# A change to a kernel

A Trainium2 kernel in raw Bass. Each change is traced through the code before it is run; then its result is given, and at the end why.

## The inputs

The reference program's inputs, by name, type and shape:

~~~text
L0_attn_a_x: float32 [4, 1024, 256]
L0_attn_a_q_w: float32 [256, 256]
L0_attn_a_q_b: float32 [256]
L0_attn_a_k_w: float32 [256, 256]
L0_attn_a_k_b: float32 [256]
L0_attn_a_v_w: float32 [256, 256]
L0_attn_a_v_b: float32 [256]
L0_attn_a_o_w: float32 [256, 256]
L0_attn_a_o_b: float32 [256]
L0_attn_b_Wq: float32 [256, 256]
L0_attn_b_bq: float32 [256]
L0_attn_b_Wk: float32 [256, 256]
L0_attn_b_bk: float32 [256]
L0_attn_b_Wv: float32 [256, 256]
L0_attn_b_bv: float32 [256]
L0_attn_b_Wo: float32 [256, 256]
L0_attn_b_bo: float32 [256]
L0_ffn_sw1: float32 [2, 256, 176]
L0_ffn_sb1: float32 [2, 176]
L0_ffn_sw2: float32 [2, 176, 256]
L0_ffn_sb2: float32 [2, 256]
L0_ffn_rw1: float32 [32, 256, 176]
L0_ffn_rb1: float32 [32, 176]
L0_ffn_rw2: float32 [32, 176, 256]
L0_ffn_rb2: float32 [32, 256]
L0_ffn_router_w: float32 [256, 32]
L0_ffn_router_b: float32 [32]
~~~

## The kernel

This version passes the check below. Parts that the changes do not touch are left out, as marked.

~~~python
from contextlib import ExitStack
import numpy as np
import concourse.bass as bass
from concourse import mybir
F32 = mybir.dt.float32
F32R = mybir.dt.float32r
BF16 = mybir.dt.bfloat16
U32 = mybir.dt.uint32
ALU = mybir.AluOpType
ACT = mybir.ActivationFunctionType
AX = mybir.AxisListType
ds = bass.ds
P = 128
B, T, D = 4, 1024, 256
H, HD = 16, 16
NL = 2
NTOK = B * T
NT = NTOK // P
BLK = 512
NBLK = NTOK // BLK
TPB = BLK // P
KD = D // P
EPS = 1e-5
NEG = -(2.0 ** 100)
NE, NSH, TOPK, HID = 32, 2, 6, 176
NCS = 3
HIDS = NCS * P
HC = HID // 2
HB = 97
TT, TJ = 384, 3
NTILE = 96
RW = 320
ID = D + NE
TRASH = TT
REG0 = TRASH + TOPK * P
STRIDE = NTOK + TT
NROWS = REG0 + NE * STRIDE
ROUTE = (("base", NE), ("trash", 8), ("ids", NT))
# ... lines 39 to 45 stand in the diff
NQB = T // P
SROWS = 68
NPHASE = 5
ENGINES = 5
def max_jobs():
    jobs = []
    for i in range(NQB):
        first = 0
        if i >= 4:
            jobs += [(i, 0, BLK, [h]) for h in range(HG)]
            first = BLK
# ... lines 57 to 61 left out
    at = 0
# ... lines 63 to 77 left out
def route_task(b, k):
    if b == B - 1:
        return out_task(NU - 1, 1) + 1 + k
    stage = 0 if k < 8 else 1 if k < 11 else 2 if k < 14 else 3
    u = 4 * b + 4 + stage
    return step_at(u) + (NJ + 2 if u < NU - 1 else 1) + k - (0, 8, 11, 14)[stage]
# ... lines 84 to 88 left out
MAX_JOBS = max_jobs()
SLOTS = exp_slots()
NJ, NS = len(MAX_JOBS), len(SLOTS)
# ... lines 92 to 97 left out
def task_bank(n):
    return JOB_BANKS[n % 3]
PRODUCTS = ((0, 0), (0, 1), (1, 0))
Q_SCALE = HD ** -0.5
def build(nc, a, out):
    qks = nc.dram_tensor("qks_scratch", (2, 2, NU, 64, T), F32, kind="Internal").ap()
    vds = nc.dram_tensor("v_scratch", (NU, P, NQB, HG * 32), F32, kind="Internal").ap()
    xd = nc.dram_tensor("x_scratch", (NTOK, D), F32, kind="Internal").ap()
# ... lines 106 to 113 stand in the diff
        def sb(name, shape, dt):
            return ctx.enter_context(nc.sbuf_tensor(name, shape, dt))
        def sem(name):
            return ctx.enter_context(nc.semaphore(name))
        split = sb("split", [P, 30720], F32R)
# ... lines 119 to 126 left out
        xs = split[:, 16384:20480].rearrange("p (r k s t) -> p r k s t", r=2, k=KD, s=2)
        w1s = split[:, 20480:22016].rearrange("p (c k s n) -> p c k s n", c=NCS, k=KD, s=2)
        w2s = split[:, 22016:23552].rearrange("p (c s n) -> p c s n", c=NCS, s=2)
        rws = split[:, 27904:28032].rearrange("p (s k e) -> p s k e", s=2, k=KD)
        xr = split[:, 28032:30080].rearrange("p (k s t) -> p k s t", k=KD, s=2)
        w2raw = split[0:W2ROWS, 0:NE * W2].bitcast(F32)
# ... lines 133 to 137 left out
        xb = x[:, 0:2048].rearrange("p (r t d) -> p r t d", r=2, t=TPB)
        mT = x[:, 2048:4096].rearrange("p (r k t) -> p r k t", r=2, k=KD)
# ... lines 140 to 146 stand in the diff
        statb = x[:, 7272:7320].rearrange("p (t s) -> p t s", s=6)
        svb = x[:, 7320:7400].rearrange("p (s t) -> p s t", s=10)
        msum, msumt = x[:, 7400:7432], x[:, 7448:7480]
# ... lines 150 to 156 stand in the diff
        hf = x[:, 2880:4416].rearrange("p (r c t) -> p r c t", r=2, c=2)
        ye = x[:, 4416:6720].rearrange("p (r j d) -> p r j d", r=3, j=TJ)
        work = sb("work", [P, 12288], F32)
# ... lines 160 to 163 left out
        vst = work[:, 2048:6144].rearrange("p (r t h c) -> p r t h c", r=2, t=TPB, h=H)
        vf = work[:, 6144:8192].rearrange("p (r f t) -> p r f t", r=2, f=2)
# ... lines 166 to 178 stand in the diff
        small = sb("small", [P, 600], F32)
# ... lines 180 to 186 left out
        b1 = small[:, 216:216 + NCS]
        b1h = small[:, 220:220 + NCS]
        bo = small[:, 272:528]
        ident = sb("ident", [P, P], F32)
        identb = sb("identb", [P, P], BF16)
        maskq = sb("maskq", [P, P], BF16)
        maskk = sb("maskk", [P, P], BF16)
# ... lines 194 to 205 stand in the diff
        s_x = [sem(f"x_loaded{q}") for q in range(4)]
# ... lines 207 to 220 left out
        s_st, s_pe, s_pv = sem("scoresT_ready"), sem("exp_done"), sem("values_done")
        s_mj, s_mr = sem("task_ready"), sem("task_done")
# ... lines 223 to 226 left out
        s_xbl, s_xps = sem("x_block_loaded"), sem("x_block_stored")
        s_xnb, s_xts = sem("rows_normalised"), [sem(f"xT_stored{r}") for r in range(2)]
        s_le, s_ee, s_sel, s_ms = (sem("logits_shifted"), sem("logits_exp"), sem("selection_ready"),
                                   sem("selection_counted"))
        s_raw = [sem(f"shared_raw_loaded{r}") for r in range(3)]
        s_wh, s_wl = sem("shared_hi_done"), sem("shared_lo_done")
        s_m2, s_y0 = sem("chunk_summed"), sem("first_half_summed")
        s_h, s_r, s_hg, s_hi, s_lo = (sem("hidden_ready"), sem("relu_done"),
                                      sem("gated_done"), sem("hidden_hi_done"), sem("hidden_lo_done"))
# ... lines 236 to 245 stand in the diff
        s_wr1, s_wr2 = sem("expert_w1_loaded"), sem("expert_w2_loaded")
# ... lines 247 to 256 left out
        s_ye, s_yt, s_ya = sem("out_copied"), sem("outT_ready"), sem("out_added")
# ... lines 258 to 263 left out
        def apart(e):
            e.sem_inc(s_apart, 1)
        def phase_end(e, L, n):
            apart(e)
            e.drain().then_inc(s_phase, 1)
            e.wait_ge(s_phase, (L * NPHASE + n + 1) * ENGINES)
            apart(e)
        @block.sync
        def _(sp):
# ... lines 273 to 276 left out
            sp.dma_start(ident[:, :], a["ident"]).then_inc(s_const, 16)
# ... lines 278 to 284 stand in the diff
                             a["zeros"].unsqueeze(1).broadcast_to([P, TJ, D])).then_inc(s_init, 16)
            with sp.Fori(0, NL) as L:
# ... lines 287 to 289 left out
                sp.dma_start(bo, a["bo"][ds(L, 1)].partition_broadcast(P).rearrange("p o d -> p (o d)")).then_inc(s_bo, 16)
# ... lines 291 to 346 left out
                def load_x_blocks(b):
                    for r in range(2):
                        at = (b * 2 + r) * BLK
                        sp.dma_start(xb[:, r], xd[at:at + BLK].rearrange("(t p) d -> p t d", p=P)).then_inc(s_xbl, 16)
                def store_x_blocks(b):
                    sp.wait_ge(s_mr, TASKS + route_task(b, 7) + 1 + 3)
                    apart(sp)
                    for r in range(2):
                        at = (b * 2 + r) * BLK
                        sp.dma_start(acc[0][at:at + BLK].rearrange("(t p) d -> p t d", p=P), xb[:, r]).then_inc(s_xps, 16)
                def store_xT(b, r):
# ... lines 358 to 363 stand in the diff
                    load_stack(r, r)
# ... lines 365 to 367 left out
                for u in range(NU):
                    if u < NU - 1:
                        load_neg_max(u + 1)
# ... lines 371 to 379 stand in the diff
# ... lines 380 to 382 left out
                        sp.dma_start(rb, a["rb"].partition_broadcast(P).rearrange("p o e -> p (o e)")).then_inc(s_rtc, 16)
# ... lines 384 to 390 left out
                    if u % 4 == 3:
                        if u > 3:
                            sp.wait_ge(s_xps, (L * NBLK + u // 4 * 2) * 16)
# ... lines 394 to 477 stand in the diff
                def load_tile(i, j):
                    t, r, G = i * 6 + j, j % 3, L * NTILE + i * 6 + j
                    e = sp.value_load(tab[0:1, ds(t * 2, 1)], min_val=0, max_val=NE - 1)
                    at = sp.value_load(tab[0:1, ds(t * 2 + 1, 1)], min_val=0, max_val=NROWS - TT)
# ... lines 482 to 508 left out
        def _(dve):
# ... lines 510 to 519 left out
            def link(ins):
                chain[0] += 1
                ins.then_inc(s_chain, 1)
# ... lines 523 to 541 left out
            with dve.Fori(0, NL) as L:
# ... lines 543 to 657 left out
                def merge_batch(b):
# ... lines 659 to 674 left out
                    dve.wait_ge(s_mr, TASKS + route_task(b, 7) + 1 + 3)
# ... lines 676 to 680 left out
                    row_var(statb, svb)
# ... lines 682 to 693 stand in the diff
                    if b or r:
                        q = 1 - r
                        dve.wait_ge(s_xts[q], (L * B + b + r) * 16)
                        apart(dve)
                    for k in range(KD):
                        n = route_task(b, 8 + 3 * r + k)
                        dve.wait_ge(s_mj, TASKS + n + 1)
                        link(v.tensor_copy(xr[:, k, 0, :], ps[:, task_bank(n), :]))
                        linked()
                        v.tensor_tensor(xr[:, k, 1, :], ps[:, task_bank(n), :], xr[:, k, 0, :].bitcast(F32),
                                        ALU.subtract).then_inc(s_mr, 1)
                def logits(b, r):
                    n = route_task(b, 10 + 3 * r)
                    dve.wait_ge(s_mj, TASKS + n + 1)
                    v.tensor_tensor(lgt[:, r * TPB:(r + 1) * TPB, :],
                                    ps[:, task_bank(n), 0:TPB * NE].rearrange("p (t e) -> p t e", e=NE),
                                    rb.unsqueeze(1).broadcast_to([P, TPB, NE]), ALU.add).then_inc(s_mr, 1)
# ... lines 711 to 748 left out
                def place_rows(b):
                    n = route_task(b, 14)
                    dve.wait_ge(s_mj, TASKS + n + 1)
                    v.tensor_tensor(cand[:, :, 0:NE], ps[:, task_bank(n), 0:8 * NE].rearrange("p (t e) -> p t e", e=NE),
                                    base.unsqueeze(1).broadcast_to([P, 8, NE]), ALU.add).then_inc(s_mr, 1)
# ... lines 754 to 757 left out
                    for t in range(8):
# ... lines 759 to 772 stand in the diff
# ... lines 773 to 778 left out
                    v.tensor_copy(msumb, msum).then_inc(s_ms, 1)
                def route_step(u):
# ... lines 781 to 790 left out
                    elif stage == 2:
                        normalise_rows(b, 1)
                        router_input(b, 1)
                        logits(b, 1)
                        shift_logits(b)
# ... lines 796 to 801 stand in the diff
                for u in range(NU - 1):
# ... lines 803 to 809 left out
# ... lines 810 to 825 stand in the diff
                    link(v.tensor_reduce(m_e, grid, AX.X, ALU.add))
                    linked()
                    square = tmp.rearrange("p (e f) -> p e f", f=NE)
                    link(v.tensor_tensor(square, lincl.rearrange("p (e f) -> p e f", f=NE),
                                         m_e.unsqueeze(1).broadcast_to([P, NE, NE]), ALU.mult))
# ... lines 831 to 842 stand in the diff
                    link(v.tensor_scalar(m_e, m_e, tau_rows, None, ALU.add))
                    linked()
                    link(v.tensor_tensor(m_e, m_e, in_e, ALU.mult))
# ... lines 846 to 894 stand in the diff
                apart(dve)
                def tile_front(i, j):
                    i, j = (i + 1, 0) if j == 6 else (i, j)
                    t, r3, r, G = i * 6 + j, j % 3, j % 2, L * NTILE + i * 6 + j
                    e = dve.value_load(tab[0:1, ds(t * 2, 1)], min_val=0, max_val=NE - 1)
                    dve.wait_ge(s_th, G * 2 + 2)
                    apart(dve)
                    v.tensor_copy(w1e[:, r, 0, :], w1raw[:, ds(e * W1, W1)]).then_inc(s_wp, 1)
# ... lines 903 to 961 left out
        def _(act):
# ... lines 963 to 970 left out
            with act.Fori(0, NL) as L:
                def root(k, sv):
                    act.wait_ge(s_var, k + 1)
                    c.activation(sv[:, 6], sv[:, 5], ACT.Sqrt).then_inc(s_sd, 1)
# ... lines 975 to 1008 left out
                def router_exp(b):
                    act.wait_ge(s_le, L * B + b + 1)
                    c.activation(rep[:, :, 0:NE], lgt, ACT.Exp).then_inc(s_ee, 1)
                def step(u):
                    U = L * NU + u
                    for s, (qt, kb, w) in enumerate(SLOTS):
                        act.wait_ge(s_pv, U * NS + s + 1)
                        for h in range(2):
                            act.wait_ge(s_st, (U * NS + s) * 2 + h + 1)
# ... lines 1018 to 1023 left out
                        if s == 2 and u > 4 and u % 4 == 3:
                            router_exp(u // 4 - 1)
                    evacuate(u, 1)
# ... lines 1027 to 1035 stand in the diff
                    for f in range(KD):
                        if f == 0:
                            act.wait_ge(s_y0, Y + 1)
# ... lines 1039 to 1057 stand in the diff
                    r, G = j % 2, L * NTILE + i * 6 + j
# ... lines 1059 to 1108 left out
        def _(pool):
# ... lines 1110 to 1114 left out
            with pool.Fori(0, NL) as L:
# ... lines 1116 to 1142 left out
                with pool.Fori(0, NT) as t:
                    xt = x[:, ds(t * D, D)]
                    p.tensor_tensor(xt, xt, bo, ALU.add).then_inc(s_bod, 1)
                def dispatch(b):
                    pool.wait_ge(s_pos, L * B + b + 1)
                    apart(pool)
# ... lines 1149 to 1165 stand in the diff
                pool.wait_ge(s_ones, L * 2 + 1)
# ... lines 1167 to 1188 left out
        def _(pe):
# ... lines 1190 to 1199 left out
            with pe.Fori(0, NL) as L:
# ... lines 1201 to 1240 left out
                def task_free(n):
                    pe.wait_ge(s_mr, TASKS + n + 1)
# ... lines 1243 to 1299 left out
                def merge_transpose(b, r):
                    pe.wait_ge(s_mr, TASKS + out_task(4 * b + 3, 1) + 1 + 3)
                    for k in range(KD):
                        n = route_task(b, 2 * r + k)
                        task_free(n)
                        apart(pe)
                        for j in range(TPB):
                            last = tr(ps[:, task_bank(n), j * P:j * P + P], attn[:, b * KD + k, TPB * r + j, :],
                                      ident[:, :])
                        last.then_inc(s_mj, 1)
                def merge_product(b, r, h):
# ... lines 1311 to 1321 left out
                    last.then_inc(s_mj, 1)
                def router_input(b, r):
                    pe.wait_ge(s_xnb, L * NBLK + b * 2 + r + 1)
                    for k in range(KD):
                        n = route_task(b, 8 + 3 * r + k)
# ... lines 1327 to 1333 stand in the diff
                    pe.wait_ge(s_mr, TASKS + route_task(b, 9 + 3 * r) + 1 + 3)
                    task_free(n)
                    for j in range(TPB):
                        for e, (ws, xp) in enumerate(PRODUCTS):
                            for k in range(KD):
                                last = mm(ps[:, task_bank(n), j * NE:j * NE + NE], xr[:, k, xp, j * P:j * P + P],
                                          rws[:, ws, k, :], start=j == 0 and e == 0 and k == 0,
                                          stop=e == 2 and k == KD - 1, skip_group_check=True)
                    last.then_inc(s_mj, 1)
                def ranks(b):
# ... lines 1344 to 1409 left out
# ... lines 1410 to 1429 stand in the diff
                        pe.wait_ge(s_xsl[blk % 2], (L * (NBLK // 2) + blk // 2 + 1) * 16)
                    pe.wait_ge(s_r, Q + 1)
                    apart(pe)
                    for e, (ws, xp) in enumerate(PRODUCTS):
                        for k in range(KD):
                            last = mm(ps[:, (blk * NCS + c) % 2, :], w1s[:, c, k, ws, :], xs[:, blk % 2, k, xp, :],
                                      start=e == 0 and k == 0, stop=e == 2 and k == KD - 1)
                    last.then_inc(s_h, 1)
                def summed(blk, c):
                    Y = L * NBLK + blk
                    pe.wait_ge(s_lo, Y * NCS + c + 1 + 3)
# ... lines 1441 to 1449 left out
                def transpose_shared(blk, f):
                    Y = L * NBLK + blk
                    pe.wait_ge(s_ye, (Y + 1) * KD + KD)
                    pe.wait_ge(s_ya, Y * 2 + f + 1)
                    for j in range(2):
                        for k in range(KD):
# ... lines 1456 to 1478 stand in the diff
                def tile_transpose(i, j):
# ... lines 1480 to 1534 left out
                phase_end(pe, L, 3)
                phase_end(pe, L, 4)
_SHAPES = dict(
    x=(B, T, D), wqkv=(NL, 3, D, D), bqkv=(NL, P, 6), wo=(NL, D, D), bo=(NL, D),
    rw=(D, NE), rb=(1, NE), w1=(D, HIDS), w2=(HIDS, D), b1=(P, NCS),
    w1r=(NE, P, W1), w2r=(NE, W2ROWS, W2), b1r=(NE, HC, 2), route=(P, sum(n for _, n in ROUTE)),
    table=(P, sum(n for _, n in TABLE)), pads=(TT, RW), zeros=(P, D),
    rows=(NL, 2, SROWS - 48, T), ident=(P, P), masks=(4, P, P))
def arrays(i):
# ... lines 1544 to 1549 left out
    bias = np.stack([np.stack([i[A + "k_b"], i[A + "q_b"], i[A + "v_b"]]),
# ... lines 1551 to 1555 left out
    w1 = np.zeros((D, HIDS), f)
    w2 = np.zeros((HIDS, D), f)
    b1 = np.zeros((HIDS,), f)
    m = NSH * HID
    w1[:, :m] = i[F + "sw1"].transpose(1, 0, 2).reshape(D, m)
    w2[:m] = i[F + "sw2"].reshape(m, D)
    b1[:m] = i[F + "sb1"].reshape(m)
    b1[m:m + NSH], w2[m:m + NSH] = 1.0, i[F + "sb2"]
    r["w1"], r["w2"], r["b1"] = w1, w2, b1.reshape(NCS, P).T
    r["w1r"] = i[F + "rw1"].reshape(NE, KD, P, HID).transpose(0, 2, 1, 3).reshape(NE, P, W1)
    w2r = np.zeros((NE, W2ROWS, W2), f)
    w2r[:, HB - 1, :D] = i[F + "rb2"]
    w2r[:, :HC] = i[F + "rw2"].reshape(NE, 2, HC, D).transpose(0, 2, 1, 3).reshape(NE, HC, W2)
# ... lines 1569 to 1576 stand in the diff
    pads = np.zeros((TT, RW), f)
# ... lines 1578 to 1581 left out
    rows = np.zeros((NL, 2, SROWS - 48, T), f)
    rows[0, 0, 16], rows[0, 0, 17] = -t, 1.0
    rows[0, 1, 16], rows[0, 1, 17] = 1.0, t
# ... lines 1585 to 1601 left out
~~~

## The check

Each version is built for the chip and then run in the instruction-level simulator with its race detector on. The run must end, and the outputs must be finite and agree with the reference within bounds. A version can fail by a data race, a semaphore race, a deadlock, NaN or inf, wrong values, a read of memory that it has not written, or a refusal by the build. The simulator fills memory that was never written with NaN and refuses most reads of bytes that still belong to an earlier tile. The race detector takes semaphore waits and drains, with what follows from them, as order. Queue order serves between TensorE's matmuls and transposes, except in the row-tile case below; on another engine it does not order a compute instruction's write after an earlier compute instruction's read, whatever the distance. It also counts as data races, when nothing orders them, two engines on one PSUM bank and 32-partition quadrant, reads included; two matmuls from different row tiles of one tiling mode into one bank and quadrant; and two Pool instructions in which different Q7 cores both read or both write the same 16 partitions, the cores being counted from each operand's start partition. A wait on an engine's compute instruction covers its earlier compute instructions. Most reads of SBUF or PSUM bytes last written under another tensor's name are refused, padding included.

## Change 1, to the kernel above

~~~diff
--- before.py
+++ after.py
@@ -39,7 +39,7 @@
 TABLE = (("lincl", NE * NE), ("thr", 11), ("tau", 1), ("tau_rows", 1))
 W1, W2 = KD * HID, 2 * D
 W2ROWS = 112
-EARLY = 11
+EARLY = 17
 UPB = T // BLK
 HG = 4
 NU = B * H // HG
@@ -106,8 +106,8 @@
     xtd = nc.dram_tensor("xT_scratch", (NBLK, P, XB), F32, kind="Internal").ap()
     rows = nc.dram_tensor("expert_rows", (NROWS, RW), F32, kind="Internal").ap()
     acc = [nc.dram_tensor(f"expert_sum{i}", (NTOK + TT, D), F32, kind="Internal").ap() for i in range(2)]
+    w2d = nc.dram_tensor("w2_scratch", (NE, W2ROWS, W2), F32, kind="Internal").ap()
     tabd = nc.dram_tensor("tile_table_scratch", (P, 2), U32, kind="Internal").ap()
-    w2d = nc.dram_tensor("w2_scratch", (NE, W2ROWS, W2), F32, kind="Internal").ap()
     rows_scratch = nc.dram_tensor("rows_scratch", (NL, 2, SROWS - 48, T), F32, kind="Internal").ap()
     ctx = ExitStack()
     with ctx:
@@ -140,7 +140,8 @@
         lgt = x[:, 3072:3328].rearrange("p (t e) -> p t e", e=NE)
         prb = x[:, 3328:3600].rearrange("p (t e) -> p t e", e=NE + 2)
         rep = x[:, 3600:3872].rearrange("p (t e) -> p t e", e=NE + 2)
-        rowb = x[:, 4096:6656].rearrange("p (r t w) -> p r t w", r=2, t=TPB)
+        rowb = [x[:, 4096:6656].rearrange("p (r t w) -> p r t w", r=2, t=TPB)] * (B - 1) + [
+            x[:, 4096:6656].rearrange("p (r t w) -> p r t w", r=2, t=TPB)]
         wo = x[:, 6656:7168]
         rb, route = x[:, 7168:7200], x[:, 7200:7272]
         base, trash, ids = (route[:, i:j] for _, i, j in columns(ROUTE))
@@ -150,7 +151,7 @@
         msumb = x[:, 7432:7448].bitcast(BF16)
         sel = x[:, 7480:7608].bitcast(BF16).rearrange("p (t e) -> p t e", e=NE)
         top = x[:, 7608:7672].rearrange("p (t e) -> p t e", e=8)
-        posu = x[:, 7672:7736].bitcast(U32)
+        posu = [x[:, 7672:7736].bitcast(U32)] * (B - 1) + [x[:, 8072:8136].bitcast(U32)]
         mx8, sm8 = x[:, 7736:7744], x[:, 7744:7752]
         cand = x[:, 7752:8072].rearrange("p (t e) -> p t e", e=NE + 8)
         xrow = x[:, 0:2880].rearrange("p (r j w) -> p r j w", r=3, j=TJ)
@@ -166,13 +167,13 @@
         mask32 = work[:, 0:4 * P].rearrange("p (m k) -> p m k", m=4)
         rwraw = work[:, 512:576].rearrange("p (k e) -> p k e", k=KD)
         wraw = work[:, 10240:11776].rearrange("p (m k n) -> p m k n", m=3, k=KD)
-        table = work[:, 4032:5069]
+        table = work[:, 10752:11789]
         lincl, thr, tau, tau_rows = (table[:, i:j] for _, i, j in columns(TABLE))
-        tmp = work[:, 5072:6096]
-        xs32 = work[:, 6144:8192].rearrange("p (r t) -> p r t", r=2)
-        raw = work[:, 8192:9728].rearrange("p (r n) -> p r n", r=3)
+        tmp = x[:, 0:1024]
+        ysum = work[:, 6144:8192].rearrange("p (r t) -> p r t", r=2)
+        hbuf = work[:, 8192:9728].rearrange("p (r t) -> p r t", r=3)
         ysb = work[:, 9728:10752].rearrange("p (f t) -> p f t", f=KD)
-        hbuf = work[:, 10752:12288].rearrange("p (r t) -> p r t", r=3)
+        raw = work[:, 0:1536].rearrange("p (r n) -> p r n", r=3)
         w1raw = work[:, 0:NE * W1]
         osb = sb("osb", [P, BLK], F32)
         sv = work[:, 11968:12288].rearrange("p (s t) -> p s t", s=10)
@@ -194,12 +195,13 @@
         trib = sb("trib", [P, P], BF16)
         oneb = sb("oneb", [P, P], BF16)
         cnt, m_e, c_e, st_e, le_e, in_e = (osb[:, NE * i:NE * i + NE] for i in range(6))
+        rend = osb[:, 480:512]
         tabf = osb[:, 192:194]
         b1e = osb[:, 194:200].rearrange("p (r c) -> p r c", r=3)
         gsel = osb[:, 200:218].rearrange("p (r j) -> p r j", r=6)
         tab = osb[0:1, 224:480].bitcast(U32)
         route_u = sb("route_u32", [P, 52], U32)
-        tab2, prow = route_u[:, 0:2], route_u[:, 2:2 + NE]
+        tab2 = route_u[:, 0:2]
         idx = route_u[:, 34:52].rearrange("p (r j) -> p r j", r=6)
         ps = ctx.enter_context(nc.psum_tensor("ps", [P, 8, BLK], F32))
         s_const, s_phase = sem("const_loaded"), sem("phase_done")
@@ -236,10 +238,9 @@
         s_init, s_b1h = sem("scratch_initialised"), sem("shared_bias_halved")
         s_pos = sem("row_indices_ready")
         s_tab, s_tst, s_tld = sem("tile_table_ready"), sem("tile_table_stored"), sem("tile_table_loaded")
-        s_pad, s_zb, s_tc = sem("pad_rows_stored"), sem("second_sum_cleared"), sem("table_constants_loaded")
+        s_pad, s_tc = sem("pad_rows_stored"), sem("table_constants_loaded")
         s_xsl = [sem(f"shared_xT_loaded{r}") for r in range(2)]
-        s_ysl = [sem(f"shared_x_loaded{r}") for r in range(2)]
-        s_yss = [sem(f"shared_x_stored{r}") for r in range(2)]
+        s_yss = [sem(f"shared_sum_stored{r}") for r in range(2)]
         s_shared = sem("shared_bias_loaded")
         s_ones = sem("bias_rows_set")
         s_disp = [sem(f"rows_dispatched{r}") for r in range(2)]
@@ -278,7 +279,6 @@
             sp.dma_start(mask32, a["masks"].rearrange("m p k -> p m k")).then_inc(s_const, 16)
             sp.dma_start(rows_scratch, a["rows"]).then_inc(s_const, 16)
             sp.dma_start(rwraw, a["rw"].rearrange("(k p) e -> p k e", p=P)).then_inc(s_const, 16)
-            sp.dma_start(w2d, a["w2r"]).then_inc(s_init, 16)
             sp.dma_start(rows[0:TT], a["pads"]).then_inc(s_init, 16)
             for i in range(2):
                 sp.dma_start(acc[i][NTOK:NTOK + TT].rearrange("(j p) d -> p j d", p=P),
@@ -358,6 +358,18 @@
                     sp.wait_ge(s_mr, TASKS + route_task(b, 9 + 3 * r) + 1 + 3)
                     apart(sp)
                     sp.dma_start(xtd[b * 2 + r], xr.rearrange("p k s t -> p (k s t)").bitcast(F32)).then_inc(s_xts[r], 16)
+                def load_w1(first, last):
+                    sp.dma_start(w1raw[:, first * W1:last * W1].rearrange("p (e n) -> p e n", n=W1),
+                                 a["w1r"][first:last].rearrange("e p n -> p e n")).then_inc(s_wr1, 16)
+                def load_w2(first, last):
+                    sp.dma_start(w2raw[:, first * W2:last * W2].rearrange("p (e n) -> p e n", n=W2),
+                                 w2d[first:last].rearrange("e p n -> p e n")).then_inc(s_wr2, 16)
+                def load_shared_xT(blk):
+                    r = blk % 2
+                    if blk >= 2:
+                        sp.wait_ge(s_h, (L * NBLK + blk - 2) * NCS + NCS)
+                        apart(sp)
+                    sp.dma_start(xs[:, r].rearrange("p k s t -> p (k s t)").bitcast(F32), xtd[blk]).then_inc(s_xsl[r], 16)
                 load_values(0, 0)
                 for r in (1, 2):
                     load_rows(r)
@@ -371,9 +383,9 @@
                     if u < NU - 3:
                         load_unit(u + 3, u % 3)
                     if u == 0:
-                        sp.wait_ge(s_init, 64)
-                        sp.dma_start(acc[1][0:NTOK].rearrange("(t p) d -> p t d", p=P),
-                                     a["zeros"].unsqueeze(1).broadcast_to([P, NT, D])).then_inc(s_zb, 16)
+                        sp.wait_ge(s_init, 48)
+                        sp.dma_start(rows[REG0:NROWS].rearrange("(e n) w -> e n w", n=STRIDE)[:, 0:TT, :],
+                                     a["pads"].unsqueeze(0).broadcast_to([NE, TT, RW])).then_inc(s_pad, 16)
                         sp.wait_ge(s_bod, (L + 1) * NT)
                         sp.dma_start(xd.rearrange("(t p) d -> p t d", p=P), xv).then_inc(s_xst, 16)
                     if u == 2:
@@ -394,84 +406,67 @@
                             sp.wait_ge(s_xnb, L * NBLK + u // 4 * 2)
                             apart(sp)
                         load_x_blocks(u // 4)
-                phase_end(sp, L, 1)
+                    if u == 12:
+                        load_w1(0, EARLY)
+                sp.wait_ge(s_pv, (L * NU + NU - 3) * NS + NS + 2)
+                apart(sp)
                 for c in range(NCS):
                     sp.dma_start(raw[:, c, 0:256].rearrange("p (k n) -> p k n", k=KD),
                                  a["w1"][:, c * P:c * P + P].rearrange("(k p) n -> p k n", p=P)).then_inc(s_raw[c], 16)
                     sp.dma_start(raw[:, c, 256:512], a["w2"][c * P:c * P + P, :]).then_inc(s_raw[c], 16)
                 sp.dma_start(b1, a["b1"]).then_inc(s_shared, 16)
-                sp.dma_start(table, a["table"]).then_inc(s_tc, 16)
-                def load_shared_xT(blk):
-                    r = blk % 2
-                    if blk >= 2:
-                        sp.wait_ge(s_h, (L * NBLK + blk - 2) * NCS + NCS)
-                        apart(sp)
-                    sp.dma_start(xs[:, r].rearrange("p k s t -> p (k s t)").bitcast(F32), xtd[blk]).then_inc(s_xsl[r], 16)
-                def load_shared_x(blk):
-                    r = blk % 2
-                    if blk >= 2:
-                        sp.wait_ge(s_yss[r], (L * (NBLK // 2) + blk // 2) * 16)
-                        apart(sp)
-                    sp.dma_start(xs32[:, r].rearrange("p (t d) -> p t d", d=D),
-                                 acc[0][blk * BLK:(blk + 1) * BLK].rearrange("(t p) d -> p t d", p=P)).then_inc(s_ysl[r], 16)
-                def store_shared_x(blk):
-                    r = blk % 2
-                    sp.wait_ge(s_ya, (L * NBLK + blk) * 2 + 2 + 1)
-                    apart(sp)
-                    sp.dma_start(acc[0][blk * BLK:(blk + 1) * BLK].rearrange("(t p) d -> p t d", p=P),
-                                 xs32[:, r].rearrange("p (t d) -> p t d", d=D)).then_inc(s_yss[r], 16)
-                def load_w1(first, last):
-                    sp.dma_start(w1raw[:, first * W1:last * W1].rearrange("p (e n) -> p e n", n=W1),
-                                 a["w1r"][first:last].rearrange("e p n -> p e n")).then_inc(s_wr1, 16)
-                def load_w2(first, last):
-                    sp.dma_start(w2raw[:, first * W2:last * W2].rearrange("p (e n) -> p e n", n=W2),
-                                 w2d[first:last].rearrange("e p n -> p e n")).then_inc(s_wr2, 16)
-                def close_regions(first, last):
-                    with sp.Fori(first, last) as e:
-                        at = sp.value_load(prow[0:1, ds(e, 1)], min_val=REG0, max_val=NROWS - TT)
-                        sp.dma_start(rows[ds(at, TT), :], a["pads"]).then_inc(s_pad, 16)
+                load_w2(16, 24)
+                sp.wait_ge(s_pv, (L * NU + NU - 2) * NS + NS + 2)
                 for r in range(2):
                     sp.wait_ge(s_xts[r], (L * B + B - 1) * 16)
                 apart(sp)
                 for blk in range(2):
                     load_shared_xT(blk)
+                phase_end(sp, L, 1)
+                sp.dma_start(table, a["table"]).then_inc(s_tc, 16)
                 load_w2(0, 8)
+                load_w2(8, 16)
+                def store_shared(blk):
+                    r = blk % 2
+                    sp.wait_ge(s_ya, (L * NBLK + blk) * 2 + 2 + 1)
+                    apart(sp)
+                    sp.dma_start(acc[1][blk * BLK:(blk + 1) * BLK].rearrange("(t p) d -> p t d", p=P),
+                                 ysum[:, r].rearrange("p (t d) -> p t d", d=D)).then_inc(s_yss[r], 16)
+                load_shared_xT(2)
                 store_x_blocks(B - 1)
-                sp.wait_ge(s_xps, (L + 1) * (NBLK * 16))
-                apart(sp)
-                for blk in range(2):
-                    load_shared_x(blk)
-                load_w2(8, 16)
+                load_shared_xT(3)
                 store_xT(B - 1, 0)
-                load_w2(16, 24)
                 store_xT(B - 1, 1)
-                load_w2(24, 32)
-                load_w1(0, EARLY)
+                load_shared_xT(4)
+                store_shared(0)
+                load_shared_xT(5)
+                store_shared(1)
+                for r in range(2):
+                    sp.wait_ge(s_xts[r], (L + 1) * (B * 16))
+                    apart(sp)
+                load_shared_xT(6)
+                store_shared(2)
+                load_shared_xT(7)
+                store_shared(3)
                 sp.wait_ge(s_tab, L + 1)
                 apart(sp)
                 sp.dma_start(tabd, tab2).then_inc(s_tst, 16)
                 sp.wait_ge(s_tst, (L + 1) * 16)
                 apart(sp)
                 sp.dma_start(tab.rearrange("o (t c) -> o t c", c=2), tabd.unsqueeze(0)).then_inc(s_tld, 16)
-                for r in range(2):
-                    sp.wait_ge(s_xts[r], (L + 1) * (B * 16))
-                    apart(sp)
-                for blk in range(NBLK):
-                    close_regions(4 * blk, 4 * blk + 4)
-                    if blk < NBLK - 2:
-                        load_shared_xT(blk + 2)
-                    store_shared_x(blk)
-                    if blk < NBLK - 2:
-                        load_shared_x(blk + 2)
+                for blk in range(4, NBLK):
+                    store_shared(blk)
+                sp.wait_ge(s_ya, (L + 1) * (NBLK * 2) + 1)
+                apart(sp)
                 load_w1(EARLY, NE)
                 for r in range(2):
                     sp.wait_ge(s_disp[r], (L + 1) * (NBLK // 2 * TPB * TOPK * 16))
                     apart(sp)
+                load_w2(24, 32)
+                for r in range(2):
                     sp.wait_ge(s_yss[r], (L + 1) * (NBLK // 2 * 16))
                     apart(sp)
-                sp.wait_ge(s_zb, (L + 1) * 16)
-                apart(sp)
-                sp.wait_ge(s_pad, (L + 1) * (NE * 16))
+                sp.wait_ge(s_pad, (L + 1) * 16)
                 apart(sp)
                 sp.wait_ge(s_tld, (L + 1) * 16)
                 phase_end(sp, L, 2)
@@ -682,12 +677,12 @@
                 def batch_scales(b):
                     row_scales(L * (B + 1) + 1 + b, svb)
                 def normalise_rows(b, r):
-                    if b or r:
+                    if 0 < b < B - 1:
                         dve.wait_ge(s_disp[r], (L * B + b) * (TPB * TOPK * 16))
                         apart(dve)
                     for j in range(TPB):
                         t = r * TPB + j
-                        last = v.tensor_scalar(rowb[:, r, j, 0:D], xb[:, r, j, :], svb[:, 8, t:t + 1],
+                        last = v.tensor_scalar(rowb[b][:, r, j, 0:D], xb[:, r, j, :], svb[:, 8, t:t + 1],
                                                svb[:, 9, t:t + 1], ALU.mult, ALU.add)
                     last.then_inc(s_xnb, 1)
                 def router_input(b, r):
@@ -759,14 +754,14 @@
                         last = v.max(top[:, t, :], cand[:, t, :])
                     link(last)
                     linked()
-                    if b:
+                    if 0 < b < B - 1:
                         for r in range(2):
                             dve.wait_ge(s_disp[r], (L * B + b) * (TPB * TOPK * 16))
                             apart(dve)
-                    v.tensor_copy(posu, top.rearrange("p t e -> p (t e)"))
+                    v.tensor_copy(posu[b], top.rearrange("p t e -> p (t e)"))
                     for r in range(2):
-                        v.tensor_copy(rowb[:, r, :, D:D + NE], lgt[:, r * TPB:(r + 1) * TPB, :])
-                        last = v.tensor_copy(rowb[:, r, :, ID], ids[:, (b * 2 + r) * TPB:(b * 2 + r + 1) * TPB])
+                        v.tensor_copy(rowb[b][:, r, :, D:D + NE], lgt[:, r * TPB:(r + 1) * TPB, :])
+                        last = v.tensor_copy(rowb[b][:, r, :, ID], ids[:, (b * 2 + r) * TPB:(b * 2 + r + 1) * TPB])
                     last.then_inc(s_pos, 1)
                     if b == 0:
                         link(v.tensor_reduce(msum, sel.rearrange("p t e -> p e t"), AX.X, ALU.add))
@@ -796,6 +791,12 @@
                     else:
                         select(b)
                         place_rows(b)
+                def weights_hi(c):
+                    dve.wait_ge(s_raw[c], (L + 1) * 32)
+                    if c == 0:
+                        dve.wait_ge(s_pv, (L * NU + NU - 2) * NS + NS + 2)
+                    v.tensor_copy(w1s[:, c, :, 0, :], raw[:, c, 0:256].rearrange("p (k n) -> p k n", k=KD))
+                    v.tensor_copy(w2s[:, c, 0, :], raw[:, c, 256:512]).then_inc(s_wh, 1)
                 for j in range(NJ):
                     max_job(0, j)
                 split_max(0)
@@ -810,16 +811,19 @@
                     route_step(u)
                     normalise(u, 1)
                 normalise(NU - 1, 0)
+                for c in range(NCS):
+                    weights_hi(c)
+                dve.wait_ge(s_shared, (L + 1) * 16)
+                v.tensor_scalar(b1h, b1, 1.0 / NSH, None, ALU.mult).then_inc(s_b1h, 1)
                 route_step(NU - 1)
                 normalise(NU - 1, 1)
                 phase_end(dve, L, 1)
-                def weights_hi(c):
-                    dve.wait_ge(s_raw[c], (L + 1) * 32)
-                    v.tensor_copy(w1s[:, c, :, 0, :], raw[:, c, 0:256].rearrange("p (k n) -> p k n", k=KD))
-                    v.tensor_copy(w2s[:, c, 0, :], raw[:, c, 256:512]).then_inc(s_wh, 1)
                 def tile_table():
                     grid = tmp[:, 0:NE * 11].rearrange("p (e k) -> p e k", k=11)
                     dve.wait_ge(s_tc, (L + 1) * 16)
+                    dve.wait_ge(s_xps, (L + 1) * (NBLK * 16))
+                    apart(dve)
+                    v.tensor_tensor(rend, cnt, base, ALU.add)
                     link(v.tensor_tensor(grid, cnt.unsqueeze(2).broadcast_to([P, NE, 11]),
                                          thr.unsqueeze(1).broadcast_to([P, NE, 11]), ALU.is_gt))
                     linked()
@@ -831,12 +835,13 @@
                     linked()
                     link(v.tensor_reduce(c_e, square, AX.X, ALU.add))
                     linked()
+                def tile_table_rows():
                     v.tensor_scalar(le_e, c_e, tau, None, ALU.is_le)
                     link(v.tensor_tensor(st_e, c_e, m_e, ALU.subtract))
                     linked()
                     v.tensor_reduce(tabf[:, 0:1], le_e, AX.X, ALU.add)
                     v.tensor_scalar(c_e, st_e, tau, None, ALU.is_le)
-                    link(v.scalar_tensor_tensor(m_e, st_e, float(-TT), base, ALU.mult, ALU.add))
+                    link(v.scalar_tensor_tensor(m_e, st_e, float(TT), rend, ALU.mult, ALU.add))
                     linked()
                     v.tensor_scalar(tab2[:, 0:1], tabf[:, 0:1], float(NE - 1), None, ALU.min)
                     v.tensor_tensor(in_e, c_e, le_e, ALU.subtract)
@@ -846,49 +851,57 @@
                     linked()
                     link(v.tensor_reduce(tabf[:, 1:2], m_e, AX.X, ALU.add))
                     linked()
-                    v.tensor_tensor(prow, cnt, base, ALU.add)
                     v.tensor_copy(tab2[:, 1:2], tabf[:, 1:2]).then_inc(s_tab, 1)
-                def hidden_split(q, c):
+                def hidden_split(blk, c):
+                    q = (L * NBLK + blk) * NCS + c
                     dve.wait_ge(s_r, q + 1 + 2)
                     dve.wait_ge(s_m2, q + 1)
                     v.tensor_copy(hsp[:, c, 0, :], hbuf[:, c, :]).then_inc(s_hi, 1)
                     dve.wait_ge(s_hi, q + 1)
                     v.tensor_tensor(hsp[:, c, 1, :], hbuf[:, c, :], hsp[:, c, 0, :].bitcast(F32),
                                     ALU.subtract).then_inc(s_lo, 1)
-                def out_add(blk, f):
+                def out_copy(blk, f):
                     r = blk % 2
-                    dve.wait_ge(s_ysl[r], (L * (NBLK // 2) + blk // 2 + 1) * 16)
+                    if blk >= 2 and f == 0:
+                        dve.wait_ge(s_yss[r], (L * (NBLK // 2) + blk // 2) * 16)
+                        apart(dve)
                     dve.wait_ge(s_yt, (L * NBLK + blk) * 2 + f + 1 + 1)
-                    half = xs32[:, r, f * BLK:f * BLK + BLK]
-                    v.tensor_tensor(half, ps[:, 6, :], half, ALU.add).then_inc(s_ya, 1)
-                def shared_block(blk):
+                    v.tensor_copy(ysum[:, r, f * BLK:f * BLK + BLK], ps[:, 6, :]).then_inc(s_ya, 1)
+                def shared_step(k):
                     for c in range(NCS):
-                        if blk and c == 2:
-                            out_add(blk - 1, 0)
-                        hidden_split((L * NBLK + blk) * NCS + c, c)
-                        if blk and c == 2:
-                            out_add(blk - 1, 1)
+                        if k < NBLK - 1:
+                            hidden_split(k + 1, c)
+                        if k and c < 2:
+                            out_copy(k - 1, c)
                 merge_batch(B - 1)
                 for c in range(NCS):
-                    weights_hi(c)
-                dve.wait_ge(s_shared, (L + 1) * 16)
-                v.tensor_scalar(b1h, b1, 1.0 / NSH, None, ALU.mult).then_inc(s_b1h, 1)
+                    hidden_split(0, c)
                 batch_scales(B - 1)
                 for r in range(2):
                     normalise_rows(B - 1, r)
-                    router_input(B - 1, r)
-                    logits(B - 1, r)
+                router_input(B - 1, 0)
+                shared_step(0)
+                logits(B - 1, 0)
+                router_input(B - 1, 1)
+                logits(B - 1, 1)
                 shift_logits(B - 1)
+                out_copy(0, 0)
                 select(B - 1)
+                for c in range(NCS):
+                    hidden_split(2, c)
+                out_copy(0, 1)
                 place_rows(B - 1)
+                shared_step(2)
                 dve.wait_ge(s_mj, TASKS + route_task(B - 1, 15) + 1)
                 v.tensor_copy(cnt, ps[:, task_bank(route_task(B - 1, 15)), 0:NE]).then_inc(s_mr, 1)
                 dve.wait_ge(s_mr, TASKS + LAYER_TASKS + 3)
                 tile_table()
-                for blk in range(NBLK):
-                    shared_block(blk)
+                shared_step(3)
+                tile_table_rows()
+                for k in range(4, NBLK):
+                    shared_step(k)
                 for f in range(2):
-                    out_add(NBLK - 1, f)
+                    out_copy(NBLK - 1, f)
                 phase_end(dve, L, 2)
                 dve.wait_ge(s_wr1, (L + 1) * 32)
                 dve.wait_ge(s_wr2, (L + 1) * 64)
@@ -1027,9 +1040,14 @@
                 for u in range(NU):
                     step(u)
                 phase_end(act, L, 1)
-                root(L * (B + 1) + B, svb)
-                router_exp(B - 1)
-                act.wait_ge(s_b1h, L + 1)
+                def relu(blk, c):
+                    Q = (L * NBLK + blk) * NCS + c
+                    act.wait_ge(s_h, Q + 1)
+                    act.wait_ge(s_lo, Q + 1)
+                    apart(act)
+                    c_ = (blk * NCS + c) % 2
+                    nc.scalar.activation(hbuf[:, c, :], ps[:, c_, :], ACT.Relu, bias=b1h[:, c:c + 1],
+                                         scale=1.0 / NSH).then_inc(s_r, 1)
                 def copy_out(blk):
                     Y = L * NBLK + blk
                     act.wait_ge(s_yt, Y * 2 + 1)
@@ -1039,19 +1057,17 @@
                         else:
                             act.wait_ge(s_m2, Y * NCS + NCS + 3)
                         c.activation(ysb[:, f], ps[:, 2 + f, :], ACT.Copy).then_inc(s_ye, 1)
-                def shared_block(blk):
-                    for k in range(NCS):
-                        Q = (L * NBLK + blk) * NCS + k
-                        act.wait_ge(s_h, Q + 1)
-                        act.wait_ge(s_lo, Q + 1)
-                        apart(act)
-                        c.activation(hbuf[:, k, :], ps[:, (blk * NCS + k) % 2, :], ACT.Relu, bias=b1h[:, k:k + 1],
-                                     scale=1.0 / NSH).then_inc(s_r, 1)
-                        if blk and k == 1:
-                            copy_out(blk - 1)
+                act.wait_ge(s_b1h, L + 1)
+                for k in range(NCS):
+                    relu(0, k)
+                root(L * (B + 1) + B, svb)
                 for blk in range(NBLK):
-                    shared_block(blk)
-                copy_out(NBLK - 1)
+                    if blk == 1:
+                        router_exp(B - 1)
+                    if blk < NBLK - 1:
+                        for k in range(NCS):
+                            relu(blk + 1, k)
+                    copy_out(blk)
                 phase_end(act, L, 2)
                 def tile_x_hi(i, j):
                     i, j = (i + 1, 0) if j == 6 else (i, j)
@@ -1149,17 +1165,20 @@
                     for t in range(2 * TPB):
                         for k in range(TOPK):
                             pool.indirect_dma_start(
-                                rows, bass.IndirectOffsetOnAxis(ap=posu[:, t * 8 + k:t * 8 + k + 1], axis=0),
-                                rowb[:, t // TPB, t % TPB, :], None).then_inc(s_disp[t // TPB], 16)
-                for b in range(B - 1):
+                                rows, bass.IndirectOffsetOnAxis(ap=posu[b][:, t * 8 + k:t * 8 + k + 1], axis=0),
+                                rowb[b][:, t // TPB, t % TPB, :], None).then_inc(s_disp[t // TPB], 16)
+                pool.wait_ge(s_pad, (L + 1) * 16)
+                apart(pool)
+                for b in range(B - 2):
                     dispatch(b)
-                phase_end(pool, L, 1)
                 for c in range(NCS):
                     pool.wait_ge(s_wh, L * NCS + c + 1)
                     p.tensor_tensor(w1s[:, c, :, 1, :], raw[:, c, 0:256].rearrange("p (k n) -> p k n", k=KD),
                                     w1s[:, c, :, 0, :].bitcast(F32), ALU.subtract)
                     p.tensor_tensor(w2s[:, c, 1, :], raw[:, c, 256:512], w2s[:, c, 0, :].bitcast(F32),
                                     ALU.subtract).then_inc(s_wl, 1)
+                phase_end(pool, L, 1)
+                dispatch(B - 2)
                 dispatch(B - 1)
                 phase_end(pool, L, 2)
                 p.memset(he[64:P].bitcast(F32).rearrange("p r s n -> p (r s n)"), 0.0).then_inc(s_ones, 1)
@@ -1327,7 +1346,7 @@
                         task_free(n)
                         apart(pe)
                         for j in range(TPB):
-                            last = tr(ps[:, task_bank(n), j * P:j * P + P], rowb[:, r, j, k * P:k * P + P], ident[:, :])
+                            last = tr(ps[:, task_bank(n), j * P:j * P + P], rowb[b][:, r, j, k * P:k * P + P], ident[:, :])
                         last.then_inc(s_mj, 1)
                 def logits(b, r):
                     n = route_task(b, 10 + 3 * r)
@@ -1410,20 +1429,6 @@
                 for u in range(NU):
                     step(u)
                 phase_end(pe, L, 1)
-                for r in range(2):
-                    merge_transpose(B - 1, r)
-                for r in range(2):
-                    for h in range(2):
-                        merge_product(B - 1, r, h)
-                for r in range(2):
-                    router_input(B - 1, r)
-                    logits(B - 1, r)
-                ranks(B - 1)
-                pe.wait_ge(s_ms, (L + 1) * B)
-                task_free(route_task(B - 1, 15))
-                apart(pe)
-                mm(ps[:, task_bank(route_task(B - 1, 15)), 0:NE], oneb[:, :], msumb, start=True,
-                   stop=True).then_inc(s_mj, 1)
                 def hidden(blk, c):
                     Q = (L * NBLK + blk) * NCS + c
                     if c == 0:
@@ -1456,23 +1461,43 @@
                             last = tr(ps[:, 6, (j * KD + k) * P:(j * KD + k) * P + P],
                                       ysb[:, k, (2 * f + j) * P:(2 * f + j) * P + P], ident[:, :])
                     last.then_inc(s_yt, 1)
-                def shared_block(blk):
-                    for c in range(NCS):
-                        hidden(blk, c)
-                        if blk and c == 2:
-                            transpose_shared(blk - 1, 0)
-                        if c >= 2:
-                            summed(blk, c - 2)
-                        elif blk:
-                            summed(blk - 1, c + 1)
-                        if blk and c == 2:
-                            transpose_shared(blk - 1, 1)
+                def shared_part(k, c):
+                    if k < NBLK - 1:
+                        hidden(k + 1, c)
+                    summed(k, c)
+                    if k and c < 2:
+                        transpose_shared(k - 1, c)
                 for c in range(NCS):
                     pe.wait_ge(s_wl, L * NCS + c + 1)
-                for blk in range(NBLK):
-                    shared_block(blk)
+                for c in range(NCS):
+                    hidden(0, c)
+                for r in range(2):
+                    merge_transpose(B - 1, r)
+                for r in range(2):
+                    for h in range(2):
+                        merge_product(B - 1, r, h)
+                shared_part(0, 0)
+                shared_part(0, 1)
+                router_input(B - 1, 0)
+                shared_part(0, 2)
+                logits(B - 1, 0)
+                router_input(B - 1, 1)
+                shared_part(1, 0)
+                logits(B - 1, 1)
+                shared_part(1, 1)
+                shared_part(1, 2)
+                ranks(B - 1)
+                shared_part(2, 0)
+                pe.wait_ge(s_ms, (L + 1) * B)
+                task_free(route_task(B - 1, 15))
+                apart(pe)
+                mm(ps[:, task_bank(route_task(B - 1, 15)), 0:NE], oneb[:, :], msumb, start=True,
+                   stop=True).then_inc(s_mj, 1)
                 for c in (1, 2):
-                    summed(NBLK - 1, c)
+                    shared_part(2, c)
+                for k in range(3, NBLK):
+                    for c in range(NCS):
+                        shared_part(k, c)
                 for f in range(2):
                     transpose_shared(NBLK - 1, f)
                 phase_end(pe, L, 2)
@@ -1569,8 +1594,8 @@
     r["w2r"] = w2r
     r["b1r"] = i[F + "rb1"].reshape(NE, 2, HC).transpose(0, 2, 1)
     e, p = np.arange(NE), np.arange(P)[:, None]
-    cols = dict(lincl=(e[None, :] <= e[:, None]).reshape(1, NE * NE), base=(REG0 + e * STRIDE)[None],
-                thr=(TT * np.arange(11))[None], tau=p, tau_rows=TT * p,
+    cols = dict(lincl=(e[None, :] <= e[:, None]).reshape(1, NE * NE), base=(REG0 + TT + e * STRIDE)[None],
+                thr=(TT * np.arange(11))[None], tau=p, tau_rows=-TT * (p + 1),
                 trash=np.concatenate([TRASH + np.arange(TOPK) * P + p, np.zeros((P, 2))], 1), ids=np.arange(NT) * P + p)
     for name, layout in (("route", ROUTE), ("table", TABLE)):
         r[name] = np.concatenate([np.broadcast_to(cols[n], (P, w)) for n, w in layout], 1).astype(f)
~~~

### Trace

**Step 1. The hunks in order.**
- EARLY goes from 11 to 17, which changes the extent of the first `load_w1`.
- The `w2d` declaration moves above `tabd`.
- `rowb` becomes a list of B views, and `posu` a list with a separate last entry at x 8072:8136.
- In `work`: `table` goes to 10752:11789, `ysum` to 6144:8192, `hbuf` to 8192:9728, `raw` to 0:1536. `tmp` goes to x 0:1024.
- `rend` takes osb 480:512; `prow` goes.
- `s_zb` and `s_ysl` go; `s_yss` is renamed.
- The `w2d` initial store goes, and the `s_init` wait falls from 64 to 48.
- `load_w1`, `load_w2` and `load_shared_xT` move up. `s_pad` becomes one broadcast store at u == 0.
- `load_w1(0, EARLY)` moves to u == 12; raw, w2 and xT loads enter phase 1.
- SP phase 2 is reordered around `store_shared` into `acc[1]`.
- DVE: the dispatch guards become `0 < b < B - 1`, `weights_hi` moves into phase 1, the tile table is split in two, and shared blocks interleave with routing.
- ACT: `relu` and `copy_out` are reordered.
- Pool: `dispatch(B - 2)` moves behind phase 1, and the low-part split moves in front of it.
- PE: `rowb[b]`, plus new interleaving.
- Host: `base` grows by TT and `tau_rows` becomes -TT*(p+1).

**Step 2. EARLY and the space in `work`.** W1 = 2*176 = 352 words. `load_w1(0, 17)` writes `w1raw[:, 0:5984]`, that is work 0:5984, which ends below `ysum` at 6144. So phase 2 buffers at 6144 and above are clear of it. `load_w1(17, 32)` covers 5984:11264, across `ysum`, `hbuf`, `ysb` and the front of `table`. It waits `s_ya >= (L+1)*16 + 1`, the completion of the final half under that counter's offset. `ysum` is also read by the stores on `s_yss`, but SP waits `s_yss` only after `load_w1(EARLY, NE)`. Does that DMA overwrite `ysum` while `store_shared(7)` still reads it? The store of block 7 reads ysum r=1, work 7168:8192, inside 5984:11264. Between `store_shared(NBLK - 1)` and `load_w1(EARLY, NE)` stand only the `s_ya` wait and `apart`. The Trainium skill's DMA page states that two DMAs on one queue are not ordered and that the second must be issued after the first's completion semaphore. The printed lines give no such wait for this pair.

**Step 3. `raw` against the early weights.** `if u == 12: load_w1(0, EARLY)` writes work 0:5984. After the loop, `sp.dma_start(raw[:, c, 0:256]...)` and the next line write work 0:1536 for c = 0..2. Does anything wait for `s_wr1` between them? The printed wait right before the raw loads is `s_pv >= (L*NU+NU-3)*NS+NS+2`, which concerns attention and not the load. So two SP DMAs write work 0:1536 with no wait for `s_wr1` between them. Even under a kind schedule, experts 0 to 3 and part of expert 4 (1536/352 = 4.36) would hold shared weights, and no later load restores columns 0:1536. This is a write pair with wrong values behind it.

**Step 4. `rowb`.** The list is `[x[:, 4096:6656]...] * (B - 1) + [x[:, 4096:6656]...]`. Both halves name the same columns, so `rowb[2]` and `rowb[3]` are identical bytes. With B = 4 the guard `if 0 < b < B - 1` holds for b = 1 and 2 only. For b = 1 the DVE waits `s_disp[r] >= (L*4+1)*384`, the count after batch 0. For b = 2 it waits for batch 1. For b = 3 there is no wait.
Pool: `phase_end(pool, L, 1)`, then `dispatch(B - 2)`, whose indirect DMAs read `rowb[2]`. DVE after the same barrier: `merge_batch(3)`, `hidden_split(0, c)`, `batch_scales(3)`, `normalise_rows(3, r)`, which writes `rowb[3][:, r, j, 0:D]`. Does another chain carry `s_disp` to DVE? The printed waits on the way are `s_mr`, `s_r`, `s_m2` and `s_hi`, fed by PE, ACT and DVE; none comes from Pool's batch-2 DMAs. SP waits `s_disp` only late in phase 2. So the write races the DMA read. `place_rows(3)` writes columns D to ID of the same rows under the same skipped guard. The lines of `merge_batch` that are left out cannot be examined.

**Step 5. `posu`.** `posu[3]` is x 8072:8136, after `cand` at 7752:8072. x holds NT*D = 8192 columns through `x[:, ds(t * D, D)]`, so it fits. For b = 3 the skipped wait is harmless here, because the bytes differ from `posu[2]`. That separate buffer justifies the guard for the indices, but `rowb` did not receive the same.

**Step 6. `w2d`.** The line `sp.dma_start(w2d, a["w2r"])` is gone, and `load_w2` still reads `w2d[first:last]`. No printed line writes `w2d`. If no left-out line writes it, the loads read NaN. The first such read is `load_w2(16, 24)`, which follows the raw loads of step 3.

**Step 7. Pads, table and counts.** `s_init` now gets pads plus two zero stores, 48, matching the wait. `s_pad` gets 16 per layer, and Pool waits (L+1)*16 before dispatching. Rows start at REG0+TT+e*STRIDE; a tile starts at rend - TT*(p-st+1), never lower than base-TT, which the pads cover. `s_wr1` totals 32 and `s_wr2` 64 per layer, as DVE expects. These close.

**Step 8. Progress in phase 2.** PE issues `hidden(0, 0..2)` first; ACT runs `relu(0, k)` before `root`; DVE does `merge_batch`, whose PE products precede `shared_part(0, 0)`. DVE splits block 0 before the scales, and PE's `summed(0, 0)` follows. `router_input` on PE comes after `shared_part(0, 1)`, which needs relus of block 1. ACT issues those after `root`, which needs only DVE's variance. No cycle shows in the printed lines. `tmp` at x 0:1024 waits for `s_xps`, the reads of `xb`.

**Step 9. Weighing.** The first pair met is `load_w1(0, EARLY)` against the raw loads in layer 0. Then comes `rowb[3]` written under `dispatch(2)`, certain to be unordered by the printed lines. Unwritten `w2d` is a second candidate, as a never-written read or NaN, resting partly on unseen lines. The forecast is a data race.

Verdict before the run: it fails with a data race (chance of passing: 3 in 100).

### Result

The version produced NaN or inf.

~~~text
NonfiniteError: w2_scratch has 458752 nan elements, 100%
~~~

## Why change 1 failed

Another version passed the same check. Against the failing version (the hunks that bear on the fault; 7 others are left out):

~~~diff
--- before.py
+++ after.py
@@ -39,7 +39,7 @@
 TABLE = (("lincl", NE * NE), ("thr", 11), ("tau", 1), ("tau_rows", 1))
 W1, W2 = KD * HID, 2 * D
 W2ROWS = 112
-EARLY = 17
+EARLY = 10
 UPB = T // BLK
 HG = 4
 NU = B * H // HG
@@ -170,10 +169,12 @@
         table = work[:, 10752:11789]
         lincl, thr, tau, tau_rows = (table[:, i:j] for _, i, j in columns(TABLE))
         tmp = x[:, 0:1024]
+        rowb = [x[:, 4096:6656].rearrange("p (r t w) -> p r t w", r=2, t=TPB)] * (B - 1) + [
+            work[:, 3584:6144].rearrange("p (r t w) -> p r t w", r=2, t=TPB)]
         ysum = work[:, 6144:8192].rearrange("p (r t) -> p r t", r=2)
         hbuf = work[:, 8192:9728].rearrange("p (r t) -> p r t", r=3)
         ysb = work[:, 9728:10752].rearrange("p (f t) -> p f t", f=KD)
-        raw = work[:, 0:1536].rearrange("p (r n) -> p r n", r=3)
+        raw = split[:, 12288:13824].bitcast(F32).rearrange("p (r n) -> p r n", r=3)
         w1raw = work[:, 0:NE * W1]
         osb = sb("osb", [P, BLK], F32)
         sv = work[:, 11968:12288].rearrange("p (s t) -> p s t", s=10)
@@ -279,6 +280,8 @@
             sp.dma_start(mask32, a["masks"].rearrange("m p k -> p m k")).then_inc(s_const, 16)
             sp.dma_start(rows_scratch, a["rows"]).then_inc(s_const, 16)
             sp.dma_start(rwraw, a["rw"].rearrange("(k p) e -> p k e", p=P)).then_inc(s_const, 16)
+            sp.dma_start(w2d, a["w2r"]).then_inc(s_init, 16)
+            sp.dma_start(wsd, a["wsh"]).then_inc(s_init, 16)
             sp.dma_start(rows[0:TT], a["pads"]).then_inc(s_init, 16)
             for i in range(2):
                 sp.dma_start(acc[i][NTOK:NTOK + TT].rearrange("(j p) d -> p j d", p=P),
@@ -383,7 +386,7 @@
                     if u < NU - 3:
                         load_unit(u + 3, u % 3)
                     if u == 0:
-                        sp.wait_ge(s_init, 48)
+                        sp.wait_ge(s_init, 80)
                         sp.dma_start(rows[REG0:NROWS].rearrange("(e n) w -> e n w", n=STRIDE)[:, 0:TT, :],
                                      a["pads"].unsqueeze(0).broadcast_to([NE, TT, RW])).then_inc(s_pad, 16)
                         sp.wait_ge(s_bod, (L + 1) * NT)
@@ -410,12 +413,10 @@
                         load_w1(0, EARLY)
                 sp.wait_ge(s_pv, (L * NU + NU - 3) * NS + NS + 2)
                 apart(sp)
-                for c in range(NCS):
-                    sp.dma_start(raw[:, c, 0:256].rearrange("p (k n) -> p k n", k=KD),
-                                 a["w1"][:, c * P:c * P + P].rearrange("(k p) n -> p k n", p=P)).then_inc(s_raw[c], 16)
-                    sp.dma_start(raw[:, c, 256:512], a["w2"][c * P:c * P + P, :]).then_inc(s_raw[c], 16)
+                sp.dma_start(raw.rearrange("p r n -> p (r n)"), wsd).then_inc(s_raw, 16)
                 sp.dma_start(b1, a["b1"]).then_inc(s_shared, 16)
                 load_w2(16, 24)
+                load_w2(27, 32)
                 sp.wait_ge(s_pv, (L * NU + NU - 2) * NS + NS + 2)
                 for r in range(2):
                     sp.wait_ge(s_xts[r], (L * B + B - 1) * 16)
@@ -456,16 +457,15 @@
                 sp.dma_start(tab.rearrange("o (t c) -> o t c", c=2), tabd.unsqueeze(0)).then_inc(s_tld, 16)
                 for blk in range(4, NBLK):
                     store_shared(blk)
-                sp.wait_ge(s_ya, (L + 1) * (NBLK * 2) + 1)
-                apart(sp)
-                load_w1(EARLY, NE)
+                load_w2(24, 27)
                 for r in range(2):
                     sp.wait_ge(s_disp[r], (L + 1) * (NBLK // 2 * TPB * TOPK * 16))
                     apart(sp)
-                load_w2(24, 32)
+                load_w1(EARLY, 17)
                 for r in range(2):
                     sp.wait_ge(s_yss[r], (L + 1) * (NBLK // 2 * 16))
                     apart(sp)
+                load_w1(17, NE)
                 sp.wait_ge(s_pad, (L + 1) * 16)
                 apart(sp)
                 sp.wait_ge(s_tld, (L + 1) * 16)
~~~

The message names `w2_scratch`, the tensor `w2d`. Change 1 removes `sp.dma_start(w2d, a["w2r"]).then_inc(s_init, 16)` and lowers the wait to `sp.wait_ge(s_init, 48)`, which exactly fits the three remaining stores. So the count still balances and nothing stalls, while `load_w2` still reads `w2d[first:last]`. The declaration's move plays no part.

The arithmetic fits one load: 8 experts * `W2ROWS` 112 * `W2` 512 = 458752, all NaN, out of 1835008 elements in the whole tensor. All four `load_w2` calls take 8 experts. The first to be issued is `load_w2(16, 24)`, so it is the likely one; the message does not name it.

The deciding rule comes from the check: memory never written is NaN. The repair restores the `w2d` store and adds one for `wsd`; five stores give 80, and `sp.wait_ge(s_init, 80)` stands before every `load_w2`. That is a cure: the data again arrives, and before the read. On a chip the code alone settles it: `a["w2r"]` would never reach `w2raw`, so the experts would use whatever the DRAM held. The effect on a chip was not run.

The trace in hindsight. Step 6 reached the cause, hedged on unseen lines, and step 9 left it as "a second candidate". Step 9 ranked it below the race of step 4, assuming that a race report would stop the run before the unwritten read. Nothing printed supports that order: `load_w2(16, 24)` stands before `phase_end(sp, L, 1)`, and `rowb[3]` is written after `phase_end(dve, L, 1)`. The removed line with the wait cut by exactly 16, set against the unchanged `w2d[first:last]` and its 8*112*512 elements, showed that this read fails on every schedule.

The other faults were not reported in this run. By the printed lines the pair in step 4 is unordered, and the passing version has none of the pairs in steps 2, 3 and 4 as they stood: `EARLY = 10` ends at 3520, `raw` moves to `split` 12288:13824, `rowb[3]` moves to `work[:, 3584:6144]`, and `load_w1(17, NE)` follows the `s_yss` waits. Step 8 says that `shared_part(0, 1)` needs relus of block 1, which is false: with the offset of 2 that `hidden_split` shows in `s_r`, the wait `s_r >= Q + 1` of `hidden(1, 1)` asks only for the three relus of block 0; that no cycle shows still stands.

To carry over. When a change removes the store that fills a scratch tensor and lowers the semaphore count to match, look for remaining reads of that tensor. A read of it that is certain on every schedule outranks a possible race that the run would meet only later.
